# A change to a kernel

A Trainium2 kernel in Tile for eight cores. Each change is traced through the code before it is run; then its result is given, and at the end why.

## The inputs

From the reference program:

~~~python
kernel_name = 'mk_sandwich_d1_jaxref_r8_123417'
~~~

The reference program's inputs, by name, type and shape, before any split over the cores:

~~~text
L0_attn_X: bfloat16 [2, 1024, 128]
L0_attn_Wq: bfloat16 [128, 128]
L0_attn_Wv: bfloat16 [128, 128]
L0_attn_q_norm_w: bfloat16 [16, 8]
L0_attn_v_norm_w: bfloat16 [16, 8]
L0_ffn_Wqkv: bfloat16 [6, 128, 3072]
L0_ffn_q_scale: bfloat16 [6, 64]
L0_ffn_k_scale: bfloat16 [6, 64]
L0_ffn_Wo: bfloat16 [6, 1024, 128]
L0_ffn_ln_g: bfloat16 [6, 128]
L0_ffn_ln_b: bfloat16 [6, 128]
L0_ffn_W1: bfloat16 [6, 128, 682]
L0_ffn_b1: bfloat16 [6, 682]
L0_ffn_W2: bfloat16 [6, 341, 128]
L0_ffn_b2: bfloat16 [6, 128]
~~~

## The kernel

This version passes the check below. Parts that the changes do not touch are left out, as marked.

~~~python
import math
import ml_dtypes
import numpy as np
import concourse.bass as bass
from concourse import mybir
BF = mybir.dt.bfloat16
F32 = mybir.dt.float32
ALU = mybir.AluOpType
ACTF = mybir.ActivationFunctionType
AX = mybir.AxisListType
NCORES = 8
DEPTH = 6
T = 256
HALO = 32
NP = 8
INNER = 341
SET_EXP = "natural_log_exp_and_others"
SET_GELU = "gelu_and_others"
C24 = float(2.0**24)
def input_shard_spec():
    return {"L0_attn_X": ("core_a", ("core_b", "hbm"), None)}
def _consts():
    p = np.arange(128)
# ... lines 24 to 27 left out
    base = (half + 0.4 * 64) / (1.4 * 64)
    sgn = np.where(d < 32, 1.0, -1.0)
    c = {}
    c["ident"] = np.eye(128)
    c["cmat"] = np.eye(128) - 1.0 / 128
    c["odiv"] = np.full((128, 128), 1.0 / 128)
    c["perm"] = np.eye(128)[p ^ 32]
    c["oblk"] = (p[:, None] // 64 == np.arange(2)[None]).astype(float)
    ow = np.zeros((128, 4, 64))
    for w in range(4):
# ... lines 38 to 43 stand in the diff
        tr = (t - 112.0)[None]
        sc = base[:, None] ** (sign_pow * tr / 16.0)
        ang = theta[:, None] * tr
        return np.stack([np.cos(ang) * sc * mul, np.sin(ang) * sc * sgn[:, None] * mul], 1).reshape(128, -1)
    c["bq"] = tab(np.arange(0.0, T), 1.0, 8.0 * 4096)
    c["bk"] = tab(np.arange(-HALO * 1.0, T), -1.0, 4096.0)
    NEG = -1.0e30
    i = (p % 32)[:, None]
    kk = np.arange(64)[None]
    c["msA"] = np.where((kk >= i) & (kk <= i + 32), 0.0, NEG)
    kt = (p % 64)[:, None]
    it = np.arange(32)[None]
    mt = np.where((kt >= it) & (kt <= it + 32), 0.0, NEG)
    c["mtA"] = np.repeat(mt[:, None], 4, 1).reshape(128, 128)
    off, cols, arrs = {}, 0, []
    for k, v in c.items():
        off[k] = (cols, v.shape[1])
        cols += v.shape[1]
        arrs.append(v)
    main = np.concatenate(arrs, 1).astype(ml_dtypes.bfloat16)
    ms_first = np.where((p[:, None] < 32) & (kk < 32), NEG, c["msA"])
    mt_first = np.repeat(mt[:, None], 4, 1)
    mt_first[:, 0] = np.where(kt < 32, NEG, mt_first[:, 0])
    rank = []
    for r in range(NCORES):
        first = r % 4 == 0
        ms = ms_first if first else c["msA"]
        mtb = mt_first.reshape(128, 128) if first else c["mtA"]
        flag = np.full((128, 1), 0.0 if first else 1.0)
        pm = np.zeros((128, 8))
        for q in range(NCORES):
            if q // 4 == r // 4 and q < r:
                pm[:, q] = 1.0
# ... lines 77 to 82 stand in the diff
    V, S, G, PE = nc.vector, nc.scalar, nc.gpsimd, nc.tensor
    main_np, off, rank_np, identf_np = _consts()
    main_d = nc.inline_tensor(main_np, name="cmain")
    rank_d = nc.inline_tensor(rank_np, name="crank")
    identf_d = nc.inline_tensor(identf_np, name="cidentf")
    NM = main_np.shape[1]
    NR = rank_np.shape[2]
    groups = [list(range(NCORES))]
# ... lines 91 to 100 stand in the diff
        x0 = cp.tile([128, 2, 128], BF, name="x0")
        nc.sync.dma_start(out=x0[:], in_=ins["L0_attn_X"].rearrange("o (t p) d -> p (o t) d", p=128))
        cm = cp.tile([128, NM], BF, name="cm")
        nc.scalar.dma_start(out=cm[:], in_=main_d[:, :])
        wqv = cp.tile([128, 2, 128], BF, name="wqv")
        nc.sync.dma_start(out=wqv[:, 0, :], in_=ins["L0_attn_Wq"][:, :])
        nc.sync.dma_start(out=wqv[:, 1, :], in_=ins["L0_attn_Wv"][:, :])
        qvw = cp.tile([128, 2, 128], BF, name="qvw")
        nc.sync.dma_start(out=qvw[:, 0, :], in_=ins["L0_attn_q_norm_w"].rearrange("h d -> (h d)").partition_broadcast(128))
        nc.sync.dma_start(out=qvw[:, 1, :], in_=ins["L0_attn_v_norm_w"].rearrange("h d -> (h d)").partition_broadcast(128))
        rk = cp.tile([128, NR], BF, name="rk")
        nc.sync.dma_start(out=rk[:], in_=rank_d[bass.ds(pid_s, 1), :, :].rearrange("o p f -> p (o f)"))
        identf = cp.tile([128, 128], F32, name="identf")
        nc.sync.dma_start(out=identf[:], in_=identf_d[:, :])
        NV = 11 * 128
        rows = cp.tile([DEPTH, NV], BF, name="rows")
        G.memset(rows[:], 0.0)
# ... lines 118 to 125 left out
        wqkv, wo, w1, w2 = [], [], [], []
        for i in range(DEPTH):
            a = wp.tile([128, 3072], BF, name=f"wqkv{i}")
# ... lines 129 to 140 left out
        def C(k, lo=0, hi=None):
            o, n = off[k]
            return cm[:, o + lo : o + (n if hi is None else hi)]
        ident = C("ident")
        msB = rk[:, 0:64]
        mtB = rk[:, 64:192]
        eps = cp.tile([128, 2], F32, name="eps")
# ... lines 148 to 151 left out
        flag = rkf[:, 0:1]
        pm = rkf[:, 1:9]
        pre = [S.preload_act_table_set(SET_EXP)]
        def nosync(a, b, why="table order"):
            tc.add_manual_dep(a.ins, b.ins.name, mybir.DependencyInfo(mybir.DependencyClass.NoSync, mybir.DependencyReason.DATA), reason=why)
        def expact(*a, **k):
            r = S.activation(*a, **k)
            nosync(r, pre[0])
            return r
        def rsqrt(out, in_, scale=1.0, bias=None, tmp_shape=None, tag="rs"):
            t = sp.tile(tmp_shape, F32, name="rst" + tag)
            expact(t[:], in_, ACTF.Ln, scale=scale, **({} if bias is None else {"bias": bias}))
            expact(out, t[:], ACTF.Exp, scale=-0.5)
        vt = cp.tile([128, 11, DEPTH], F32, name="vt")
        vps = pp.tile([128, 11, 8], BF, name="vps", tag="ps")
# ... lines 167 to 169 left out
        def layernorm_nat(src, dst, mv_name):
            mv = sp.tile([128, 2, 2], F32, name="mv" + mv_name)
            for t in range(2):
                st = sp.tile([128, 6], F32, name="st" + mv_name)
                V.bn_stats(st[:], src[t])
                V.bn_aggr(mv[:, t, :], st[:])
            rs = sp.tile([128, 2, 1], F32, name="rs" + mv_name)
            rsqrt(rs[:], mv[:, :, 1:2], bias=eps[:, 0:1], tmp_shape=[128, 2, 1], tag="ln")
            for t in range(2):
                V.tensor_scalar(dst[t], src[t], mv[:, t, 0:1], rs[:, t, :], op0=ALU.subtract, op1=ALU.mult)
        kn = cp.tile([128, 2, 128], BF, name="kn")
        layernorm_nat([x0[:, t, :] for t in range(2)], [kn[:, t, :] for t in range(2)], "a")
        tps = pp.tile([128, 4, 128], BF, name="tps", tag="ps")
        for t in range(2):
            PE.transpose(tps[:, t, :], kn[:, t, :], ident)
            PE.transpose(tps[:, 2 + t, :], wqv[:, t, :], ident)
        tsb = cp.tile([128, 4, 128], BF, name="tsb")
        S.copy(tsb[:], tps[:])
        qvn = cp.tile([128, 2, 256], BF, name="qvn")
        qv = ps("qv")
        for t in range(2):
            PE.matmul(qv[:, 256 * t : 256 * t + 256], tsb[:, t, :], tsb[:, 2:4, :], start=True, stop=True)
        sq = sp.tile([128, 512], F32, name="sq0")
        S.square(sq[:], qv[:])
        ss0 = sp.tile([128, 64], F32, name="ss0")
        V.tensor_reduce(ss0[:], sq[:].rearrange("p (g e) -> p g e", e=8), axis=AX.X, op=ALU.add)
        rr0 = sp.tile([128, 64], F32, name="rr0")
        rsqrt(rr0[:], ss0[:], scale=0.125, bias=eps[:, 1:2], tmp_shape=[128, 64], tag="rms")
        qvf = sp.tile([128, 512], F32, name="qvf")
        V.tensor_tensor(qvf[:].rearrange("p (g e) -> p g e", e=8), qv[:].rearrange("p (g e) -> p g e", e=8), rr0[:].unsqueeze(2).to_broadcast([128, 64, 8]), op=ALU.mult)
        V.tensor_tensor(qvn[:], qvf[:].rearrange("p (t c) -> p t c", t=2), qvw[:].rearrange("p a b -> p (a b)").unsqueeze(1).to_broadcast([128, 2, 256]), op=ALU.mult)
        sps = ps("sps")
        for t in range(2):
            PE.matmul(sps[:, 128 * t : 128 * t + 128], kn[:, t, :], qvn[:, t, 128:256], start=True, stop=True)
        bmA = C("bm")
        sm = sp.tile([128, 2, 16, 8], F32, name="sm")
        V.tensor_tensor(sm[:], sps[:, 0:256].rearrange("p (t h e) -> p t h e", t=2, e=8), bmA.unsqueeze(1).unsqueeze(3).to_broadcast([128, 2, 16, 8]), op=ALU.mult)
# ... lines 207 to 218 stand in the diff
        qT = cp.tile([128, 2, 128], BF, name="qT")
        S.copy(qT[:], qtp[:])
        oloc = cp.tile([128, 2, 128], F32, name="oloc")
        for t in range(2):
            kv = sp.tile([128, 16, 8, 8], BF, name="kv")
            V.tensor_tensor(
                kv[:],
                kn[:, t, :].rearrange("p (h d) -> p h d", d=8).unsqueeze(3).to_broadcast([128, 16, 8, 8]),
                qvn[:, t, 128:256].rearrange("p (h e) -> p h e", e=8).unsqueeze(2).to_broadcast([128, 16, 8, 8]),
                op=ALU.mult,
            )
            for hh in range(2):
                cs = ps("cs")
                PE.matmul(cs[:], C("tri"), kv[:, 8 * hh : 8 * hh + 8].rearrange("p h d e -> p (h d e)"), start=True, stop=True)
                pr = sp.tile([128, 64, 8], F32, name="pr")
                V.tensor_tensor(pr[:], cs[:].rearrange("p (g e) -> p g e", e=8), qvn[:, t, 64 * hh : 64 * hh + 64].unsqueeze(2).to_broadcast([128, 64, 8]), op=ALU.mult)
                V.tensor_reduce(
                    oloc[:, t, 64 * hh : 64 * hh + 64].rearrange("p (h e) -> p h e", e=8),
                    pr[:].rearrange("p (h d) e -> p h e d", d=8),
                    axis=AX.X,
                    op=ALU.add,
                )
        gm = sp.tile([128, 8, 8], F32, name="gm")
        V.tensor_tensor(gm[:], gath[:], pm.unsqueeze(2).to_broadcast([128, 8, 8]), op=ALU.mult)
        car = sp.tile([128, 2, 8], F32, name="car")
        V.tensor_reduce(car[:, 0, :], gm[:].rearrange("p r e -> p e r"), axis=AX.X, op=ALU.add)
        V.tensor_tensor(car[:, 1, :], car[:, 0, :], sc[:, 0, :], op=ALU.add)
        cb = sp.tile([128, 2, 16, 8], BF, name="cb")
        V.tensor_tensor(cb[:], bmA.unsqueeze(1).unsqueeze(3).to_broadcast([128, 2, 16, 8]), car[:].unsqueeze(2).to_broadcast([128, 2, 16, 8]), op=ALU.mult)
        ocp = ps("ocp")
        for t in range(2):
            PE.matmul(ocp[:, 128 * t : 128 * t + 128], qT[:, t, :], cb[:, t].rearrange("p h e -> p (h e)"), start=True, stop=True)
        osum = sp.tile([128, 2, 128], F32, name="osum")
        V.tensor_tensor(osum[:], ocp[:, 0:256].rearrange("p (t c) -> p t c", t=2), oloc[:], op=ALU.add)
        oln = sp.tile([128, 2, 128], F32, name="oln")
        layernorm_nat([osum[:, t, :] for t in range(2)], [oln[:, t, :] for t in range(2)], "b")
        x1 = cp.tile([128, 2, 128], F32, name="x1")
        V.tensor_tensor(x1[:], oln[:], x0[:], op=ALU.add)
        xin = sp.tile([128, 2, 128], F32, name="xin")
        layernorm_nat([x1[:, t, :] for t in range(2)], [xin[:, t, :] for t in range(2)], "c")
        xtp = ps("xtp")
        for t in range(2):
# ... lines 261 to 508 stand in the diff
~~~

## The check

Each version is built for the chip and then run in the instruction-level simulator with its race detector on. The run must end, and the outputs must be finite and agree with the reference within bounds. A version can fail by a data race, a semaphore race, a deadlock, NaN or inf, wrong values, a read of memory that it has not written, or a refusal by the build. The simulator fills memory that was never written with NaN and refuses most reads of bytes that still belong to an earlier tile. Tile gives a tile its slot at its first write; tiles of one tag take their slots in the order in which the code first writes them, while other ready work may be reordered; a deadlock over slots is found when the kernel is built.

## Change 1, to the kernel above

~~~diff
--- before.py
+++ after.py
@@ -38,6 +38,14 @@
         ow[32 * w : 32 * w + 32, w, :] = 1.0
     c["ow"] = ow.reshape(128, 256)
     c["ndelta"] = -(p[:, None] % 32 == np.arange(32)[None]).astype(float)
+    s16 = np.zeros((128, 8, 16))
+    sbt = np.zeros((128, 8, 128))
+    for j in range(8):
+        for par in range(2):
+            s16[64 * par : 64 * par + 64, j, 2 * j + par] = 1.0
+            sbt[2 * j + par, j, 64 * par : 64 * par + 64] = 1.0
+    c["s16"] = s16.reshape(128, 128)
+    c["sbt"] = sbt.reshape(128, 1024)
     c["tri"] = (p[:, None] <= p[None]).astype(float)
     c["bm"] = (p[:, None] // 8 == np.arange(16)[None]).astype(float)
     def tab(t, sign_pow, mul):
@@ -77,6 +85,91 @@
         rank.append(np.concatenate([ms, mtb, flag, pm, np.zeros((128, 1))], 1))
     rank = np.stack(rank).astype(ml_dtypes.bfloat16)
     return main, off, rank, np.eye(128, dtype=np.float32)
+HOP = 170
+class _Val:
+    def __init__(self, tag=None, ap=None):
+        self.tag, self.ap, self.writers, self.refs, self.slot = tag, ap, [], 0, None
+class _Op:
+    __slots__ = ("eng", "cost", "fn", "deps", "succ", "vals", "prio", "left", "ready", "fin", "mode", "idx")
+class _Sched:
+    def __init__(self, slots):
+        self.ops, self.slots = [], slots
+    def op(self, eng, cost, fn, r=(), w=(), after=(), mode=0):
+        o = _Op()
+        o.eng, o.cost, o.fn, o.mode, o.idx = eng, cost, fn, mode, len(self.ops)
+        o.deps, o.succ, o.vals = set(), [], list(dict.fromkeys([*r, *w]))
+        for v in r:
+            o.deps.update(v.writers)
+        for v in w:
+            if v.tag is not None:
+                o.deps.update(v.writers)
+            v.writers.append(o)
+        o.deps.update(after)
+        for v in o.vals:
+            v.refs += 1
+        self.ops.append(o)
+        return o
+    def run(self):
+        for o in self.ops:
+            for d in o.deps:
+                d.succ.append(o)
+        for o in reversed(self.ops):
+            o.prio = o.cost + max([s.prio + (HOP if s.eng != o.eng else 0) for s in o.succ], default=0)
+            o.left, o.ready = len(o.deps), 0.0
+        free = {k: [(0.0, t) for t in v] for k, v in self.slots.items()}
+        lastref = {}
+        efree, emode = {}, {}
+        ready = [o for o in self.ops if not o.left]
+        done = 0
+        while done < len(self.ops):
+            best = None
+            cand = []
+            for o in ready:
+                t = max(o.ready, efree.get(o.eng, 0.0))
+                if o.mode != emode.get(o.eng, 0):
+                    t += 60
+                ok = True
+                for v in o.vals:
+                    if v.tag is not None and v.slot is None:
+                        if not free[v.tag]:
+                            ok = False
+                            break
+                        t = max(t, min(free[v.tag], key=lambda x: x[0])[0])
+                if ok:
+                    cand.append((t, o))
+            assert cand, "no schedulable operation: " + str([(k, len(v)) for k, v in free.items() if not v])
+            tmin = {}
+            for t, o in cand:
+                tmin[o.eng] = min(tmin.get(o.eng, 1e18), t)
+            eng = min(tmin, key=tmin.get)
+            t, o = max(((t, o) for t, o in cand if o.eng == eng and t <= tmin[eng] + 60), key=lambda x: (x[1].prio, -x[1].idx))
+            ready.remove(o)
+            for v in o.vals:
+                if v.tag is not None and v.slot is None:
+                    k = min(range(len(free[v.tag])), key=lambda q: free[v.tag][q][0])
+                    v.slot = free[v.tag].pop(k)[1]
+                    v.ap = v.slot
+            o.fn()
+            o.fin = t + o.cost
+            efree[o.eng] = o.fin
+            emode[o.eng] = o.mode
+            for v in o.vals:
+                v.refs -= 1
+                if v.tag is not None:
+                    lastref[id(v)] = max(lastref.get(id(v), 0.0), o.fin)
+                    if v.refs == 0:
+                        free[v.tag].append((lastref[id(v)] + HOP, v.slot))
+            for s in o.succ:
+                s.left -= 1
+                s.ready = max(s.ready, o.fin + (HOP if s.eng != o.eng else 0))
+                if not s.left:
+                    ready.append(s)
+            done += 1
+        return max(efree.values())
+def _act(n):
+    return 93 + 0.77 * n
+def _dve(n, fast=False):
+    return 68 + (0.52 if fast else 1.04) * n
 def kernel(tc, ins, outs):
     from contextlib import ExitStack
     nc = tc.nc
@@ -91,10 +184,25 @@
     with ExitStack() as es:
         cp = es.enter_context(tc.sbuf_pool(name="cp", bufs=1))
         wp = es.enter_context(tc.sbuf_pool(name="wp", bufs=1))
-        sp = es.enter_context(tc.sbuf_pool(name="sp", bufs=2))
-        pp = es.enter_context(tc.psum_pool(name="pp", bufs=8))
+        sp = es.enter_context(tc.sbuf_pool(name="sp", bufs=1))
+        es1 = es.enter_context(ExitStack())
+        pp = es1.enter_context(tc.psum_pool(name="pp", bufs=8))
         def ps(name="ps", dt=F32, n=512):
             return pp.tile([128, n], dt, name=name, tag="ps")
+        gath = cp.tile([128, 8, 8], F32, name="gath")
+        evx = [cp.tile([128, 8, 33], BF, name=f"evx{i}") for i in range(DEPTH)]
+        evy = [cp.tile([128, 8, 2], BF, name=f"evy{i}") for i in range(DEPTH)]
+        eo = cp.tile([128, 8, 256], BF, name="eo")
+        cc = es.enter_context(
+            tc.collective(
+                replica_groups=groups,
+                shared_outs=[gath[:], eo[:]] + [e[:] for e in evx] + [e[:] for e in evy],
+                sems=2 + 2 * DEPTH,
+            )
+        )
+        def gather(dst, src, k):
+            inc = cc.remote_dma_broadcast_einops(dst, src, remote_sem=cc.sems[k], repeat="R p f -> S p R f")
+            cc.wait_inc(cc.sems[k], inc, acquire=[dst])
         pid_s = nc.sync.partition_id()
         pid_v = nc.vector.partition_id()
         prev_v = nc.vector.snap((pid_v + 7) % 8)
@@ -207,12 +315,9 @@
         sc = cp.tile([128, 3, 8], F32, name="sc")
         V.tensor_reduce(sc[:, 0:2, :], sm[:].rearrange("p t h e -> p t e h"), axis=AX.X, op=ALU.add)
         V.tensor_tensor(sc[:, 2, :], sc[:, 0, :], sc[:, 1, :], op=ALU.add)
-        gath = cp.tile([128, 8, 8], F32, name="gath")
         send0 = cp.tile([128, 8], F32, name="send0")
         V.tensor_copy(send0[:], sc[:, 2, :])
-        with tc.collective(replica_groups=groups, shared_outs=[gath[:]], sems=1) as cc:
-            inc = cc.remote_dma_broadcast_einops(gath[:], send0[:], remote_sem=cc.sems[0], repeat="R p f -> S p R f")
-            cc.wait_inc(cc.sems[0], inc, acquire=[gath[:]])
+        gather(gath[:], send0[:], 0)
         qtp = pp.tile([128, 2, 128], BF, name="qtp", tag="ps")
         for t in range(2):
             PE.transpose(qtp[:, t, :], qvn[:, t, 0:128], ident)
@@ -261,248 +366,320 @@
             PE.transpose(xtp[:, 128 * t : 128 * t + 128], xin[:, t, :], identf[:])
         XT = sp.tile([128, T], F32, name="XT")
         V.tensor_copy(XT[:], xtp[:, 0:256])
-        last_gelu = [None]
-        def exchange_x(XT, i):
-            hx = sp.tile([128, 33], BF, name="hx")
-            V.tensor_copy(hx[:], XT[:, T - 33 : T])
-            ev = cp.tile([128, 8, 33], BF, name=f"evx{i}")
-            with tc.collective(replica_groups=groups, shared_outs=[ev[:]], sems=1) as cc:
-                inc = cc.remote_dma_broadcast_einops(ev[:], hx[:], remote_sem=cc.sems[0], repeat="R p f -> S p R f")
-                cc.wait_inc(cc.sems[0], inc, acquire=[ev[:]])
-            return ev
-        def exchange_y(YT, i):
-            hy = sp.tile([128, 2], BF, name="hy")
-            V.tensor_copy(hy[:], YT[:, T - 2 : T])
-            ev = cp.tile([128, 8, 2], BF, name=f"evy{i}")
-            with tc.collective(replica_groups=groups, shared_outs=[ev[:]], sems=1) as cc:
-                inc = cc.remote_dma_broadcast_einops(ev[:], hy[:], remote_sem=cc.sems[0], repeat="R p f -> S p R f")
-                cc.wait_inc(cc.sems[0], inc, acquire=[ev[:]])
-            return ev
-        def write_shift(XS, base, XT, lo, hi):
-            S.copy(XS[0:64, base + lo : base + hi], XT[0:64, lo:hi])
-            n = hi + 1 if hi < T else hi
-            V.tensor_copy(XS[64:128, base + lo + 1 : base + n], XT[64:128, lo : n - 1])
+        XT0 = cp.tile([128, T], F32, name="XT0")
+        V.tensor_copy(XT0[:], xtp[:, 0:256])
+        b1c = cp.tile([128, 6, DEPTH], F32, name="b1c")
+        lnb = cp.tile([128, DEPTH], BF, name="lnb")
+        V.tensor_copy(lnb[:], vt[:, 7, :])
+        CH = [128, 128, 85]
+        fb = pp.tile([128, 512], F32, name="fb", tag="ps")
+        V.memset(fb[:, 0 : 6 * DEPTH], 0.0)
         for i in range(DEPTH):
-            evx = exchange_x(XT, i)
-            XS = sp.tile([128, HALO + T], BF, name="XS")
-            write_shift(XS, HALO, XT, 128, T)
-            write_shift(XS, HALO, XT, 0, 128)
-            qtab = sp.tile([128, 2, T], BF, name="qtab")
-            ktab = sp.tile([128, 2, HALO + T], BF, name="ktab")
-            G.tensor_scalar(qtab[:], C("bq").rearrange("p (a t) -> p a t", a=2), vt[:, 9, i : i + 1], None, op0=ALU.mult)
-            G.tensor_scalar(ktab[:], C("bk").rearrange("p (a t) -> p a t", a=2), vt[:, 10, i : i + 1], None, op0=ALU.mult)
-            V.tensor_scalar(XS[0:64, 0:32], evx[0:64, bass.ds(prev_v, 1), 1:33].rearrange("p o f -> p (o f)"), flag[0:64], None, op0=ALU.mult)
-            V.tensor_scalar(XS[64:128, 0:33], evx[64:128, bass.ds(prev_v, 1), 0:33].rearrange("p o f -> p (o f)"), flag[64:128], None, op0=ALU.mult)
-            KH = sp.tile([128, NP, HALO + T], BF, name="KH")
-            QH = sp.tile([128, NP, T], BF, name="QH")
-            def qk(kind, lo, n):
+            for c in range(6):
+                n = CH[c % 3]
+                o = 341 * (c // 3) + 128 * (c % 3)
+                PE.matmul(fb[0:n, 6 * i + c : 6 * i + c + 1], w1[i][:, o : o + n], lnb[:, i : i + 1], start=True, stop=True, skip_group_check=True)
+            G.tensor_scalar(w1[i][:], w1[i][:], vt[:, 6, i : i + 1], None, op0=ALU.mult)
+        w1g = w1
+        V.tensor_tensor(b1c[:], fb[:, 0 : 6 * DEPTH].rearrange("p (i c) -> p c i", c=6), vt[:, 0:6, :], op=ALU.add)
+        es1.close()
+        pb = es.enter_context(tc.psum_pool(name="pb", bufs=1))
+        banks = [pb.tile([128, 512], F32, name=f"bank{k}") for k in range(8)]
+        def many(tag, n, shape, dt=BF):
+            return [cp.tile(shape, dt, name=f"{tag}_{k}") for k in range(n)]
+        sch = _Sched(
+            {
+                "ps": banks,
+                "qb": many("qb", 6, [128, 512]),
+                "sq": many("sq", 8, [128, 512]),
+                "t12": many("t12", 8, [128, 2, 512]),
+                "ssb": many("ssb", 4, [128, 128], F32),
+                "lt": many("lt", 4, [128, 128], F32),
+                "rn": many("rn", 4, [128, 128]),
+                "rbs": many("rbs", 5, [128, 512]),
+                "m": many("m", 3, [128, 8], F32),
+                "dm": many("dm", 4, [128, 8, 32]),
+                "pt": many("pt", 4, [128, 4, 4, 32]),
+                "rd": many("rd", 4, [128, 8]),
+                "oT": many("oT", 4, [128, 512]),
+                "csq": many("csq", 2, [128, T]),
+                "rst": many("rst", 2, [128, T], F32),
+                "rsf": many("rsf", 2, [128, T], F32),
+                "xn": many("xn", 2, [128, T]),
+                "gl": many("gl", 3, [128, T], F32),
+                "hT": many("hT", 2, [128, 3, T]),
+                "tab": many("tab", 2, [128, 2 * T + 2 * HALO + 2 * T]),
+            }
+        )
+        op = sch.op
+        Val = _Val
+        XSt = many("XS", 2, [128, HALO + T + 2])
+        YSt = many("YS", 2, [128, T + 2])
+        XTt = many("XT", 2, [128, T], F32)
+        YTt = many("YT", 2, [128, T], F32)
+        KHt = many("KH", 2, [128, NP, HALO + T])
+        QHt = many("QH", 2, [128, NP, T])
+        V2t = many("V2", 3, [128, 4, NP, 64])
+        for t_ in XSt:
+            G.memset(t_[0:64, HALO + T : HALO + T + 2], 0.0)
+        for t_ in YSt:
+            G.memset(t_[0:64, T : T + 2], 0.0)
+            V.memset(t_[64:128, T : T + 2], 0.0)
+        def layer(i, XT, vXT):
+            XS, YS, YT, KH, QH, XN = XSt[i % 2], YSt[i % 2], YTt[i % 2], KHt[i % 2], QHt[i % 2], XTt[i % 2]
+            vXSa, vXSb, vh = Val(), Val(), Val()
+            op("ACT", _act(T), lambda: S.copy(XS[0:64, HALO : HALO + T], XT[0:64, :]), r=[vXT], w=[vXSa])
+            op("DVE", 200, lambda: V.tensor_copy(XS[64:128, HALO + 1 : HALO + T + 1], XT[64:128, :]), r=[vXT], w=[vXSb])
+            vev = Val()
+            op("POOL", 100, lambda: None, r=[vXSa, vXSb], w=[vev])
+            vev2 = Val()
+            def sendx():
+                gather(evx[i][:], XS[:, HALO + T - HALO : HALO + T + 1], 2 + 2 * i)
+            op("POOL", 60, sendx, r=[vXSa, vXSb], w=[vev])
+            op("NET", 1500, lambda: None, r=[vev], w=[vev2])
+            def halo():
+                V.tensor_scalar(XS[0:64, 0:32], evx[i][0:64, bass.ds(prev_v, 1), 0:32].rearrange("p o f -> p (o f)"), flag[0:64], None, op0=ALU.mult)
+                V.tensor_scalar(XS[64:128, 0:33], evx[i][64:128, bass.ds(prev_v, 1), 0:33].rearrange("p o f -> p (o f)"), flag[64:128], None, op0=ALU.mult)
+            op("DVE", 250, halo, r=[vev2], w=[vh])
+            tab = Val("tab")
+            def mktab():
+                G.tensor_scalar(tab.ap[:, 0 : 2 * T], C("bq"), vt[:, 9, i : i + 1], None, op0=ALU.mult)
+                G.tensor_scalar(tab.ap[:, 2 * T :], C("bk"), vt[:, 10, i : i + 1], None, op0=ALU.mult)
+            op("POOL", 3200, mktab, w=[tab])
+            vH = {}
+            def qk(kind, lo, n, xdeps, g):
                 wofs = 0 if kind == "q" else 1024
-                tab_ = qtab if kind == "q" else ktab
                 tb = 0 if kind == "q" else HALO
                 dst = QH if kind == "q" else KH
                 hp = min(512 // n, NP)
+                N = hp * n
                 rhs = XS[:, HALO + lo : HALO + lo + n]
-                ss = pp.tile([128, 16], F32, name="ss", tag="ps")
-                t12s = []
+                ss = Val("ps")
+                us = []
                 for h0 in range(0, NP, hp):
-                    pj = ps("pj")
-                    pjv = pj[:, 0 : hp * n]
-                    for j in range(hp):
-                        c0 = wofs + 128 * (h0 + j)
-                        PE.matmul(pj[:, j * n : j * n + n], wqkv[i][:, c0 : c0 + 128], rhs, start=True, stop=True)
-                    qb = sp.tile([128, hp, n], BF, name=f"qb{n}", bufs=4)
-                    S.copy(qb[:], pjv.rearrange("p (j n) -> p j n", n=n))
-                    sqb = sp.tile([128, hp, n], BF, name=f"sqb{n}", bufs=4)
-                    G.tensor_tensor(sqb[:], qb[:], qb[:], op=ALU.mult)
-                    t12 = sp.tile([128, 2, hp, n], BF, name=f"t12{n}", bufs=4)
-                    V.tensor_tensor(
-                        t12[:],
-                        qb[:].unsqueeze(1).to_broadcast([128, 2, hp, n]),
-                        tab_[:, :, tb + lo : tb + lo + n].unsqueeze(2).to_broadcast([128, 2, hp, n]),
-                        op=ALU.mult,
-                    )
-                    t12s.append(t12)
-                    for j in range(hp):
-                        PE.matmul(ss[0:n, 2 * (h0 + j) : 2 * (h0 + j) + 2], sqb[:, j, :], C("oblk"), start=True, stop=True)
-                ssb = sp.tile([128, 16], F32, name="ssb", bufs=4)
-                V.tensor_scalar(ssb[0:n], ss[0:n], 1e-24, None, op0=ALU.max)
-                rn = sp.tile([128, 16], BF, name="rn", bufs=4)
-                lt = sp.tile([128, 16], F32, name="lt", bufs=4)
-                expact(lt[0:n], ssb[0:n], ACTF.Ln, scale=C24)
-                expact(rn[0:n], lt[0:n], ACTF.Exp, scale=-0.5)
-                for hi_, h0 in enumerate(range(0, NP, hp)):
-                    rb = ps("rb")
-                    for j in range(hp):
+                    pj, qb, sq, t12 = Val("ps"), Val("qb"), Val("sq"), Val("t12")
+                    def proj(pj=pj, h0=h0):
+                        for j in range(hp):
+                            c0 = wofs + 128 * (h0 + j)
+                            PE.matmul(pj.ap[:, j * n : j * n + n], wqkv[i][:, c0 : c0 + 128], rhs, start=True, stop=True)
+                    op("PE", hp * max(56, 0.43 * n), proj, r=xdeps, w=[pj])
+                    op("ACT", _act(N), lambda qb=qb, pj=pj: S.copy(qb.ap[:, 0:N], pj.ap[:, 0:N]), r=[pj], w=[qb])
+                    op("POOL", 2.1 * N + 50, lambda qb=qb, sq=sq: G.tensor_tensor(sq.ap[:, 0:N], qb.ap[:, 0:N], qb.ap[:, 0:N], op=ALU.mult), r=[qb], w=[sq])
+                    def mt12(t12=t12, qb=qb):
+                        if kind == "q":
+                            tv = tab.ap[:, 0 : 2 * T].rearrange("p (a t) -> p a t", a=2)
+                        else:
+                            tv = tab.ap[:, 2 * T :].rearrange("p (a t) -> p a t", a=2)
+                        V.tensor_tensor(
+                            t12.ap[:, :, 0:N].rearrange("p a (j n) -> p a j n", n=n),
+                            qb.ap[:, 0:N].rearrange("p (j n) -> p j n", n=n).unsqueeze(1).to_broadcast([128, 2, hp, n]),
+                            tv[:, :, tb + lo : tb + lo + n].unsqueeze(2).to_broadcast([128, 2, hp, n]),
+                            op=ALU.mult,
+                        )
+                    op("DVE", _dve(2 * N, True), mt12, r=[qb, tab], w=[t12])
+                    def mss(sq=sq, h0=h0):
+                        for j in range(hp):
+                            jj = h0 + j
+                            PE.matmul(ss.ap[0:16, 0:n], C("s16", 16 * jj, 16 * jj + 16), sq.ap[:, j * n : j * n + n], start=(jj == 0), stop=(jj == NP - 1), skip_group_check=True)
+                    op("PE", hp * max(56, 0.43 * n), mss, r=[sq], w=[ss])
+                    us.append((h0, t12))
+                ssb, lt, rn = Val("ssb"), Val("lt"), Val("rn")
+                op("DVE", _dve(n), lambda: V.tensor_scalar(ssb.ap[0:16, 0:n], ss.ap[0:16, 0:n], 1e-24, None, op0=ALU.max), r=[ss], w=[ssb])
+                op("ACT", _act(n), lambda: expact(lt.ap[0:16, 0:n], ssb.ap[0:16, 0:n], ACTF.Ln, scale=C24), r=[ssb], w=[lt])
+                op("ACT", _act(n), lambda: expact(rn.ap[0:16, 0:n], lt.ap[0:16, 0:n], ACTF.Exp, scale=-0.5), r=[lt], w=[rn])
+                for h0, t12 in us:
+                    rb, rbs, rot = Val("ps"), Val("rbs"), Val("ps")
+                    def mrb(rb=rb, h0=h0):
+                        for j in range(hp):
+                            jj = h0 + j
+                            PE.matmul(rb.ap[:, j * n : j * n + n], C("sbt", 128 * jj, 128 * jj + 128)[0:16], rn.ap[0:16, 0:n], start=True, stop=True)
+                    op("PE", hp * max(56, 0.43 * n), mrb, r=[rn], w=[rb])
+                    e = op("ACT", _act(N), lambda rb=rb, rbs=rbs: S.copy(rbs.ap[:, 0:N], rb.ap[:, 0:N]), r=[rb], w=[rbs])
+                    def mrot(rot=rot, t12=t12):
+                        PE.matmul(rot.ap[:, 0:N], ident, t12.ap[:, 0, 0:N], start=True, stop=False)
+                        PE.matmul(rot.ap[:, 0:N], C("perm"), t12.ap[:, 1, 0:N], start=False, stop=True)
+                    op("PE", 0.86 * N, mrot, r=[t12, rbs], w=[rot])
+                    vo = Val()
+                    def fin(rot=rot, rbs=rbs, h0=h0):
+                        V.tensor_tensor(
+                            dst[:, h0 : h0 + hp, tb + lo : tb + lo + n],
+                            rot.ap[:, 0:N].rearrange("p (j n) -> p j n", n=n),
+                            rbs.ap[:, 0:N].rearrange("p (j n) -> p j n", n=n),
+                            op=ALU.mult,
+                        )
+                    op("DVE", _dve(N), fin, r=[rot, rbs], w=[vo])
+                    vH.setdefault(g, []).append(vo)
+            xd = [vXSa, vXSb]
+            qk("k", 128, 128, xd, "kA")
+            qk("q", 128, 128, xd, "qA")
+            qk("k", 0, 128, [*xd, vh], "kB")
+            qk("q", 0, 128, [*xd, vh], "qB")
+            qk("k", -HALO, HALO, [vh], "kh")
+            wv = wqkv[i][:, 2048:3072].rearrange("p (j a d) -> p j a d", a=2, d=64)
+            def vproj(ph, V2):
+                vs = []
+                for w in range(4):
+                    vp, vv = Val("ps"), Val()
+                    c0 = 128 * ph + 32 * w
+                    def mv(vp=vp, c0=c0):
                         for par in range(2):
-                            h = 2 * (h0 + j) + par
-                            PE.matmul(rb[64 * par : 64 * par + 64, j * n : j * n + n], rn[0:n, h : h + 1].to_broadcast([n, 64]), ident[0:n, 0:n], start=True, stop=True)
-                    rbs = sp.tile([128, hp * n], BF, name=f"rbs{n}", bufs=4)
-                    S.copy(rbs[:], rb[:, 0 : hp * n])
-                    rot = ps("rot")
-                    t12 = t12s[hi_]
-                    PE.matmul(rot[:, 0 : hp * n], ident, t12[:, 0].rearrange("p j n -> p (j n)"), start=True, stop=False)
-                    PE.matmul(rot[:, 0 : hp * n], C("perm"), t12[:, 1].rearrange("p j n -> p (j n)"), start=False, stop=True)
-                    V.tensor_tensor(
-                        dst[:, h0 : h0 + hp, tb + lo : tb + lo + n],
-                        rot[:, 0 : hp * n].rearrange("p (j n) -> p j n", n=n),
-                        rbs[:].rearrange("p (j n) -> p j n", n=n),
-                        op=ALU.mult,
-                    )
-            def vproj(ph):
-                v2 = sp.tile([128, 4, NP, 64], BF, name="v2")
-                wv = wqkv[i][:, 2048:3072].rearrange("p (j a d) -> p j a d", a=2, d=64)
-                for w in range(4):
-                    c0 = 128 * ph + 32 * w
-                    vp = ps("vp")
-                    for par in range(2):
-                        PE.matmul(vp[64 * par : 64 * par + 64, :], XS[:, c0 : c0 + 64], wv[:, :, par, :], start=True, stop=True)
-                    S.copy(v2[:, w].rearrange("p j d -> p (j d)"), vp[:])
-                return v2
-            def attn(ph, v2):
+                            PE.matmul(vp.ap[64 * par : 64 * par + 64, :], XS[:, c0 : c0 + 64], wv[:, :, par, :], start=True, stop=True)
+                    op("PE", 440, mv, r=xd if c0 else [*xd, vh], w=[vp])
+                    op("ACT", _act(512), lambda vp=vp, w=w: S.copy(V2[:, w].rearrange("p j d -> p (j d)"), vp.ap[:]), r=[vp], w=[vv])
+                    vs.append(vv)
+                return vs
+            def attn(ph, V2, vs, qd, kd):
                 q0 = 128 * ph
                 ms = C("msA") if ph else msB
-                mt = (C("mtA") if ph else mtB).rearrange("p (w t) -> p w t", w=4)
-                m = sp.tile([128, 8, 2], F32, name="m")
+                mt = C("mtA") if ph else mtB
+                dms = []
                 for par in range(2):
-                    s_ = ps("s")
-                    PE.matmul(s_[:], ident, ms.unsqueeze(1).to_broadcast([128, 8, 64]), start=True, stop=False, skip_group_check=True)
-                    for j in range(NP):
-                        for w in range(4):
-                            PE.matmul(
-                                s_[32 * w : 32 * w + 32, 64 * j : 64 * j + 64],
-                                QH[64 * par : 64 * par + 64, j, q0 + 32 * w : q0 + 32 * w + 32],
-                                KH[64 * par : 64 * par + 64, j, q0 + 32 * w : q0 + 32 * w + 64],
-                                start=False,
-                                stop=True,
-                                skip_group_check=True,
-                            )
-                    V.tensor_reduce(m[:, :, par], s_[:].rearrange("p (j k) -> p j k", k=64), axis=AX.X, op=ALU.max)
-                dm = sp.tile([128, 2, 8, 32], BF, name="dm")
-                G.tensor_tensor(
-                    dm[:].rearrange("p a j t -> p j a t"),
-                    m[:].unsqueeze(3).to_broadcast([128, 8, 2, 32]),
-                    C("ndelta").unsqueeze(1).unsqueeze(1).to_broadcast([128, 8, 2, 32]),
-                    op=ALU.mult,
-                )
-                pt = sp.tile([128, 8, 4, 32], BF, name="pt")
-                for wb in range(2):
-                    st = ps("st")
-                    stv = st[:].rearrange("p (w j t) -> p w j t", w=2, j=8)
-                    PE.matmul(st[:], ident, mt[:, 2 * wb : 2 * wb + 2].unsqueeze(2).to_broadcast([128, 2, 8, 32]), start=True, stop=False, skip_group_check=True)
-                    for w in range(2):
-                        for par in range(2):
-                            PE.matmul(
-                                st[64 * par : 64 * par + 64, 256 * w : 256 * w + 256],
-                                C("ow", 64 * (2 * wb + w), 64 * (2 * wb + w) + 64),
-                                dm[:, par].rearrange("p j t -> p (j t)"),
-                                start=False,
-                                stop=False,
-                                skip_group_check=True,
-                            )
-                    for w in range(2):
-                        ww = 2 * wb + w
+                    s_, m, dm = Val("ps"), Val("m"), Val("dm")
+                    def msc(s_=s_, par=par):
+                        PE.matmul(s_.ap[:], ident, ms.unsqueeze(1).to_broadcast([128, 8, 64]), start=True, stop=False, skip_group_check=True)
                         for j in range(NP):
-                            for par in range(2):
+                            for w in range(4):
                                 PE.matmul(
-                                    stv[64 * par : 64 * par + 64, w, j, :],
-                                    KH[64 * par : 64 * par + 64, j, q0 + 32 * ww : q0 + 32 * ww + 64],
-                                    QH[64 * par : 64 * par + 64, j, q0 + 32 * ww : q0 + 32 * ww + 32],
+                                    s_.ap[32 * w : 32 * w + 32, 64 * j : 64 * j + 64],
+                                    QH[64 * par : 64 * par + 64, j, q0 + 32 * w : q0 + 32 * w + 32],
+                                    KH[64 * par : 64 * par + 64, j, q0 + 32 * w : q0 + 32 * w + 64],
                                     start=False,
                                     stop=True,
                                     skip_group_check=True,
                                 )
-                    expact(pt[:, :, 2 * wb : 2 * wb + 2, :].rearrange("p j w t -> p w j t"), stv, ACTF.Exp)
-                den = pp.tile([128, 16], F32, name="den", tag="ps")
-                for j in range(NP):
-                    PE.matmul(den[:, 2 * j : 2 * j + 2], pt[:, j].rearrange("p w t -> p (w t)"), C("oblk"), start=True, stop=True)
-                rd = sp.tile([128, 16], F32, name="rd")
-                V.reciprocal(rd[:], den[:])
-                rdb = sp.tile([128, 16], BF, name="rdb")
-                V.tensor_copy(rdb[:], rd[:])
-                oT = sp.tile([128, 8, 128], BF, name="oT")
-                for jb in range(2):
-                    rb = ps("rb2")
-                    for j in range(4):
-                        for par in range(2):
-                            h = 2 * (4 * jb + j) + par
-                            PE.matmul(rb[64 * par : 64 * par + 64, 128 * j : 128 * j + 128], rdb[:, h : h + 1].to_broadcast([128, 64]), ident, start=True, stop=True)
-                    rbs = sp.tile([128, 512], BF, name="rbs2")
-                    S.copy(rbs[:], rb[:])
-                    ov = ps("ov")
-                    for j in range(4):
+                    op("PE", 560, msc, r=[*qd, *kd], w=[s_], mode=1)
+                    op("DVE", 598, lambda s_=s_, m=m: V.tensor_reduce(m.ap[:], s_.ap[:].rearrange("p (j k) -> p j k", k=64), axis=AX.X, op=ALU.max), r=[s_], w=[m])
+                    def mdm(m=m, dm=dm):
+                        G.tensor_tensor(
+                            dm.ap[:],
+                            m.ap[:].unsqueeze(2).to_broadcast([128, 8, 32]),
+                            C("ndelta").unsqueeze(1).to_broadcast([128, 8, 32]),
+                            op=ALU.mult,
+                        )
+                    op("POOL", 560, mdm, r=[m], w=[dm])
+                    dms.append(dm)
+                yp = Val("ps")
+                for u in range(2):
+                    st, pt = Val("ps"), Val("pt")
+                    def mst(st=st, u=u):
+                        stv = st.ap[:].rearrange("p (j w t) -> p j w t", j=4, w=4)
+                        PE.matmul(st.ap[:], ident, mt.unsqueeze(1).to_broadcast([128, 4, 128]), start=True, stop=False, skip_group_check=True)
                         for w in range(4):
                             for par in range(2):
                                 PE.matmul(
-                                    ov[64 * par : 64 * par + 64, 128 * j + 32 * w : 128 * j + 32 * w + 32],
-                                    v2[64 * par : 64 * par + 64, w, 4 * jb + j, :],
-                                    pt[64 * par : 64 * par + 64, 4 * jb + j, w, :],
-                                    start=True,
-                                    stop=True,
+                                    stv[64 * par : 64 * par + 64, :, w, :],
+                                    C("ow", 64 * w, 64 * w + 64),
+                                    dms[par].ap[:, 4 * u : 4 * u + 4, :],
+                                    start=False,
+                                    stop=False,
                                     skip_group_check=True,
                                 )
-                    V.tensor_tensor(oT[:, 4 * jb : 4 * jb + 4, :].rearrange("p j t -> p (j t)"), ov[:], rbs[:], op=ALU.mult)
-                yp = pp.tile([128, 128], F32, name="yp", tag="ps")
-                for j in range(NP):
-                    PE.matmul(yp[:], wo[i][:, j, :], oT[:, j, :], start=(j == 0), stop=(j == NP - 1))
-                V.tensor_tensor(YT[:, q0 : q0 + 128], yp[:], XT[:, q0 : q0 + 128], op=ALU.add)
-            YT = sp.tile([128, T], F32, name="YT")
-            YS = sp.tile([128, T], BF, name="YS")
-            qk("k", 128, 128)
-            qk("k", 0, 128)
-            qk("q", 128, 128)
-            v2 = vproj(1)
-            attn(1, v2)
-            evy = exchange_y(YT, i)
-            write_shift(YS, 0, YT, 128, T)
-            qk("k", -32, 32)
-            qk("q", 0, 128)
-            v2 = vproj(0)
-            attn(0, v2)
-            write_shift(YS, 0, YT, 0, 128)
-            V.tensor_scalar(YS[64:128, 0:1], evy[64:128, bass.ds(prev_v, 1), 1:2].rearrange("p o f -> p (o f)"), flag[64:128], None, op0=ALU.mult)
-            cps = ps("cps")
-            PE.matmul(cps[:, 0:T], C("cmat"), YS[:], start=True, stop=True)
-            csq = sp.tile([128, T], BF, name="csq")
-            S.square(csq[:], cps[:, 0:T])
-            vps_ = ps("vps")
-            PE.matmul(vps_[:, 0:T], C("odiv"), csq[:], start=True, stop=True)
-            rs = sp.tile([128, T], F32, name="rsf")
-            rsqrt(rs[:], vps_[:, 0:T], bias=eps[:, 0:1], tmp_shape=[128, T], tag="ffn")
-            xh = sp.tile([128, T], F32, name="xh")
-            V.tensor_tensor(xh[:], cps[:, 0:T], rs[:], op=ALU.mult)
-            xn = sp.tile([128, T], BF, name="xn")
-            V.tensor_scalar(xn[:], xh[:], vt[:, 6, i : i + 1], vt[:, 7, i : i + 1], op0=ALU.mult, op1=ALU.add)
-            hT = sp.tile([128, 3, T], BF, name="hT")
-            CH = [128, 128, 85]
+                        for w in range(4):
+                            for j in range(4):
+                                for par in range(2):
+                                    PE.matmul(
+                                        stv[64 * par : 64 * par + 64, j, w, :],
+                                        KH[64 * par : 64 * par + 64, 4 * u + j, q0 + 32 * w : q0 + 32 * w + 64],
+                                        QH[64 * par : 64 * par + 64, 4 * u + j, q0 + 32 * w : q0 + 32 * w + 32],
+                                        start=False,
+                                        stop=True,
+                                        skip_group_check=True,
+                                    )
+                    op("PE", 1000, mst, r=[*dms, *qd, *kd], w=[st], mode=1)
+                    op("ACT", _act(512), lambda st=st, pt=pt: expact(pt.ap[:].rearrange("p j w t -> p (j w t)"), st.ap[:], ACTF.Exp), r=[st], w=[pt])
+                    den, rd, rb, rbs, ov, oT = Val("ps"), Val("rd"), Val("ps"), Val("rbs"), Val("ps"), Val("oT")
+                    def mden(den=den, pt=pt):
+                        for j in range(4):
+                            PE.matmul(den.ap[:, 2 * j : 2 * j + 2], pt.ap[:, j].rearrange("p w t -> p (w t)"), C("oblk"), start=True, stop=True)
+                    op("PE", 100, mden, r=[pt], w=[den])
+                    def mrd(den=den, rd=rd):
+                        with nc.allow_low_precision("probability weights are bf16"):
+                            V.reciprocal(rd.ap[:], den.ap[:, 0:8])
+                    op("DVE", 115, mrd, r=[den], w=[rd])
+                    def mrb(rb=rb, rd=rd):
+                        for j in range(4):
+                            for par in range(2):
+                                PE.matmul(rb.ap[64 * par : 64 * par + 64, 128 * j : 128 * j + 128], rd.ap[:, 2 * j + par : 2 * j + par + 1].to_broadcast([128, 64]), ident, start=True, stop=True)
+                    op("PE", 440, mrb, r=[rd], w=[rb])
+                    op("ACT", _act(512), lambda rb=rb, rbs=rbs: S.copy(rbs.ap[:], rb.ap[:]), r=[rb], w=[rbs])
+                    def mav(ov=ov, pt=pt, u=u):
+                        for j in range(4):
+                            for w in range(4):
+                                for par in range(2):
+                                    PE.matmul(
+                                        ov.ap[64 * par : 64 * par + 64, 128 * j + 32 * w : 128 * j + 32 * w + 32],
+                                        V2[64 * par : 64 * par + 64, w, 4 * u + j, :],
+                                        pt.ap[64 * par : 64 * par + 64, j, w, :],
+                                        start=True,
+                                        stop=True,
+                                        skip_group_check=True,
+                                    )
+                    op("PE", 700, mav, r=[pt, *vs], w=[ov], mode=1)
+                    op("DVE", _dve(512), lambda oT=oT, ov=ov, rbs=rbs: V.tensor_tensor(oT.ap[:], ov.ap[:], rbs.ap[:], op=ALU.mult), r=[ov, rbs], w=[oT])
+                    def mwo(oT=oT, u=u):
+                        for j in range(4):
+                            PE.matmul(yp.ap[:, 0:128], wo[i][:, 4 * u + j, :], oT.ap[:, 128 * j : 128 * j + 128], start=(u + j == 0), stop=(u + j == 4), skip_group_check=True)
+                    op("PE", 240, mwo, r=[oT], w=[yp])
+                vy = Val()
+                op("DVE", _dve(128), lambda: V.tensor_tensor(YT[:, q0 : q0 + 128], yp.ap[:, 0:128], XT[:, q0 : q0 + 128], op=ALU.add), r=[yp], w=[vy])
+                vys = Val()
+                op("ACT", _act(128), lambda: S.copy(YS[0:64, q0 : q0 + 128], YT[0:64, q0 : q0 + 128]), r=[vy], w=[vys])
+                op("DVE", 140, lambda: V.tensor_copy(YS[64:128, q0 + 1 : q0 + 129], YT[64:128, q0 : q0 + 128]), r=[vy], w=[vys])
+                return vy, vys
+            VA, VB = V2t[(2 * i) % 3], V2t[(2 * i + 1) % 3]
+            vA = vproj(1, VA)
+            vyA, vysA = attn(1, VA, vA, vH["qA"], vH["kA"] + vH["kB"])
+            vs1, vs2 = Val(), Val()
+            op("POOL", 60, lambda: gather(evy[i][:], YS[:, T : T + 2], 3 + 2 * i), r=[vysA], w=[vs1])
+            op("NET", 1500, lambda: None, r=[vs1], w=[vs2])
+            vB = vproj(0, VB)
+            vyB, vysB = attn(0, VB, vB, vH["qB"], vH["kB"] + vH["kh"])
+            vyh = Val()
+            op("DVE", 90, lambda: V.tensor_scalar(YS[64:128, 0:1], evy[i][64:128, bass.ds(prev_v, 1), 0:1].rearrange("p o f -> p (o f)"), flag[64:128], None, op0=ALU.mult), r=[vs2], w=[vyh])
+            cps, csq, vps, rst, rsf, xn = Val("ps"), Val("csq"), Val("ps"), Val("rst"), Val("rsf"), Val("xn")
+            op("PE", 110, lambda: PE.matmul(cps.ap[:, 0:T], C("cmat"), YS[:, 0:T], start=True, stop=True), r=[vysA, vysB, vyh], w=[cps])
+            op("ACT", _act(T), lambda: S.square(csq.ap[:], cps.ap[:, 0:T]), r=[cps], w=[csq])
+            op("PE", 110, lambda: PE.matmul(vps.ap[:, 0:T], C("odiv"), csq.ap[:], start=True, stop=True), r=[csq], w=[vps])
+            op("ACT", _act(T) + 90, lambda: expact(rst.ap[:], vps.ap[:, 0:T], ACTF.Ln, bias=eps[:, 0:1]), r=[vps], w=[rst])
+            op("ACT", _act(T), lambda: expact(rsf.ap[:], rst.ap[:], ACTF.Exp, scale=-0.5), r=[rst], w=[rsf])
+            op("DVE", _dve(T), lambda: V.tensor_tensor(xn.ap[:], cps.ap[:, 0:T], rsf.ap[:], op=ALU.mult), r=[cps, rsf], w=[xn])
+            hT, zp, lastg = Val("hT"), Val("ps"), None
             for c in range(3):
                 n = CH[c]
-                gp = ps("gp")
-                PE.matmul(gp[0:n, 0:T], w1[i][:, 341 + 128 * c : 341 + 128 * c + n], xn[:], start=True, stop=True)
-                gl = sp.tile([128, T], F32, name="gl")
-                lg = S.activation(gl[0:n], gp[0:n, 0:T], ACTF.Gelu, bias=vt[0:n, 3 + c, i : i + 1])
-                ap_ = ps("ap")
-                PE.matmul(ap_[0:n, 0:T], w1[i][:, 128 * c : 128 * c + n], xn[:], start=True, stop=True)
-                V.scalar_tensor_tensor(hT[0:n, c, :], ap_[0:n, 0:T], vt[0:n, c, i : i + 1], gl[0:n], op0=ALU.add, op1=ALU.mult)
-            pre[0] = S.preload_act_table_set(SET_EXP)
-            nosync(pre[0], lg)
-            zp = ps("zp")
-            for c in range(3):
-                n = CH[c]
-                PE.matmul(zp[:, 0:T], w2[i][0:n, c, :], hT[0:n, c, :], start=(c == 0), stop=(c == 2))
-            XT = sp.tile([128, T], F32, name="XT")
-            V.scalar_tensor_tensor(XT[:], zp[:, 0:T], vt[:, 8, i : i + 1], YT[:], op0=ALU.add, op1=ALU.add)
-        otp = ps("otp")
-        for t in range(2):
-            PE.transpose(otp[:, 128 * t : 128 * t + 128], XT[:, 128 * t : 128 * t + 128], identf[:])
+                ga, gl = Val("ps"), Val("gl")
+                def mg(ga=ga, c=c, n=n):
+                    PE.matmul(ga.ap[0:n, 0:T], w1g[i][:, 341 + 128 * c : 341 + 128 * c + n], xn.ap[:], start=True, stop=True)
+                    PE.matmul(ga.ap[0:n, T : 2 * T], w1g[i][:, 128 * c : 128 * c + n], xn.ap[:], start=True, stop=True)
+                op("PE", 220, mg, r=[xn], w=[ga])
+                def mgl(ga=ga, gl=gl, c=c, n=n):
+                    lg[0] = S.activation(gl.ap[0:n], ga.ap[0:n, 0:T], ACTF.Gelu, bias=b1c[0:n, 3 + c, i : i + 1])
+                lastg = op("ACT", _act(T) + 90, mgl, r=[ga], w=[gl])
+                vhc = Val()
+                op("DVE", _dve(T) + 90, lambda ga=ga, gl=gl, c=c, n=n: V.scalar_tensor_tensor(hT.ap[0:n, c, :], ga.ap[0:n, T : 2 * T], b1c[0:n, c, i : i + 1], gl.ap[0:n], op0=ALU.add, op1=ALU.mult), r=[ga, gl], w=[vhc, hT])
+                op("PE", 110, lambda c=c, n=n: PE.matmul(zp.ap[:, 0:T], w2[i][0:n, c, :], hT.ap[0:n, c, :], start=(c == 0), stop=(c == 2)), r=[vhc, hT], w=[zp])
+            def reload():
+                pre[0] = S.preload_act_table_set(SET_EXP)
+                nosync(pre[0], lg[0])
+            if i < DEPTH - 1 or True:
+                rl = op("ACT", 1283, reload, after=[lastg])
+            vXN = Val()
+            op("DVE", _dve(T) + 60, lambda: V.scalar_tensor_tensor(XN[:], zp.ap[:, 0:T], vt[:, 8, i : i + 1], YT[:], op0=ALU.add, op1=ALU.add), r=[zp, vyA, vyB], w=[vXN])
+            return XN, vXN, rl
+        lg = [None]
+        XTc, vXT = XT0, Val()
+        for i in range(DEPTH):
+            XTc, vXT, _ = layer(i, XTc, vXT)
+        sch.run()
+        xt_last = XTc
+        otp = banks[0]
+        for t in range(2):
+            PE.transpose(otp[:, 128 * t : 128 * t + 128], xt_last[:, 128 * t : 128 * t + 128], identf[:])
         xo = sp.tile([128, 2, 128], F32, name="xo")
         V.tensor_copy(xo[:].rearrange("p t d -> p (t d)"), otp[:, 0:256])
         yo = sp.tile([128, 2, 128], F32, name="yo")
         layernorm_nat([xo[:, t, :] for t in range(2)], [yo[:, t, :] for t in range(2)], "d")
         ob = cp.tile([128, 256], BF, name="ob")
         V.tensor_tensor(ob[:], yo[:].rearrange("p t d -> p (t d)"), x1[:].rearrange("p t d -> p (t d)"), op=ALU.add)
-        eo = cp.tile([128, 8, 256], BF, name="eo")
-        with tc.collective(replica_groups=groups, shared_outs=[eo[:]], sems=1) as cc:
-            inc = cc.remote_dma_broadcast_einops(eo[:], ob[:], remote_sem=cc.sems[0], repeat="R p f -> S p R f")
-            cc.wait_inc(cc.sems[0], inc, acquire=[eo[:]])
+        gather(eo[:], ob[:], 1)
         od = outs[0].rearrange("b l d -> (b l) d").rearrange("(r t p) d -> p r t d", r=8, t=2, p=128)
         nc.sync.dma_start(out=od, in_=eo[:].rearrange("p r (t d) -> p r t d", t=2))
~~~

### Trace

**Step 1. Hunks in order.**
- Constants: `s16` [128,128] and `sbt` [128,1024] join `main`.
- `_Sched`: a Python list scheduler that decides the order in which instructions are written. `_Val` carries tags and slots.
- Pools: `sp` drops to `bufs=1`; `pp` moves under `es1`. One collective now stays open, with 14 semaphores and `gath`, `eo`, `evx`, `evy` declared up front.
- `gath`: the first exchange becomes `gather(..., 0)`.
- Layers: `XT0`, `b1c`, `lnb` and `fb` are added. `w1` is scaled in place, `pp` closes, and `pb` makes eight fixed banks. The body becomes `op(...)` closures over XS, YS, KH, QH, V2 and tagged slots.
- Tail: `otp = banks[0]`, and `gather(eo[:], ob[:], 1)`.

**Step 2. Constants and norm matmuls.** `s16` slice j has 16 columns, with ones at 2j+par. The matmul gives `ss[0:16, n]`, started at `jj == 0` and stopped at 7. Its two halves are ordered because `ss` is tagged: `o.deps.update(v.writers)`. The slot belongs to that value until `ssb` reads it, so no other `start` clears its bits. `sbt[2j+par, j, ...]` with K=16 broadcasts row 2j+par to 64 partitions. Correct.

**Step 3. Folding the LN weight.** For c=0..2 the weight offset is 0,128,256; for c=3..5 it is 341,469,597. Both match the later slices. The `fb` matmuls each start, which clears bits and not data, so earlier columns survive. The in-place product on `w1[i]` follows its matmuls in code order. W1ᵀb plus the old bias is the right fold. The memset of `fb` is fp32 on VectorE, which the Trainium skill's PSUM page allows.

**Step 4. Semaphores.** The indices are 0, 1, 2+2i and 3+2i. For i=0 they are 2 and 3; for i=5, 12 and 13. That is 14 distinct, each used by one `gather`, whose send precedes its wait. No shared count appears.

**Step 5. Space, in padded bytes per partition.** The visible `cp` singles with the exchange buffers come to 27232 (`cm` 6784, `eo` 4096, `evx` 3264). Weights are 6 × 10336 = 62016, taking `wo` as 2048, `w1` as 1376 and `w2` as 768 from their uses. Scheduler slots come to 68064. XS, YS, XT, YT, KH, QH and V2 give 36096. `sp` gives about 17376. The total is 210784 against about 208 KiB. It fits by about 2 KiB, although the sizes in the left-out lines cannot be checked.

**Step 6. XS geometry.** Own data goes to `XS[0:64, HALO : HALO + T]`, columns 32..287, and `XS[64:128, HALO + 1 : HALO + T + 1]`, columns 33..288. The memset covers only lower columns 288..289. The halo writes lower 0..31 and `XS[64:128, 0:33]`, upper 0..32. Upper column 32, holding X[-1], therefore has one writer: `halo`. The send takes columns 256..288, all written. Its 33 columns line up with the halo destinations.

**Step 7. Who reads upper column 32?**
- `qk("q", 0, ...)` and `qk("k", 0, ...)` read from column 32 and list `vh`. Closed.
- `qk("k", -HALO, ...)` reads columns 0..31 and lists `vh`. Closed.
- `qk` at 128 starts at column 160. Closed.
- `vproj(1)` starts at 128. Closed.
- `vproj(0)`: the read is `XS[:, c0 : c0 + 64]` with `c0 = 32 * w`. At w=0 it covers 0..63 and has `vh`. At w=1, c0=32 and it covers 32..95, including upper column 32. The dependency is `r=xd if c0 else [*xd, vh]`, so c0=32 gets only `xd`, without `vh`. At w=2 and 3 the columns begin at 64 and 96.

So w=1 lacks an edge on the only writer of a column that it reads. Whether it is written ahead of `halo` depends on the schedule.

**Step 8. Layer 0 by the scheduler's clock.** At t=0 the ready operations are the six `mktab` on POOL and the two XS copies. POOL takes layer 0's `mktab` at 0 and is held until 3200. The ACT copy ends at about 290 and the DVE copy at 200. `sendx` becomes ready at about 460, but POOL is not free until 3200. It then ends no earlier than 3260; `NET` adds 170 + 1500, and another hop follows, so `halo` cannot be picked before about 5100.

PE becomes ready at about 460. Four projections at 224 run to about 1356. `vproj(1)` is four at 440, to about 3116. The `mss` operations need `sq`, which needs POOL after 3200, and scores need QH and KH. PE's ready candidates near 3116 are thus `vproj(0)` w=1..3.

Is a bank available? Eight have been handed out, but the first `pj` copy runs on ACT at about 854..1341 and returns its bank at about 1511. w=1 is the first of its group by index or priority. It is picked near 3116, well before `halo`. If `vproj(0)` outranked `vproj(1)`, it would be earlier still.

**Step 9. What the machine does.** The matmul is written ahead of `halo`. Tile follows the order in which the code writes accesses, so it makes the later halo write wait for the read and cannot invert them. On layer 0, XS_0 is a fresh `cp` tile; nothing has written partitions 64..127 of column 32. The stationary operand contains those bytes, filled with NaN. V2 row 0 of each parity half for w=1 becomes NaN, and `mav` carries it into `ov`, since even a zero weight times NaN is NaN.

**Step 10. Remaining places.** YS upper columns 256..257 are covered by the memset and the ph=1 copy, and upper column 0 by `vyh` before `cps`. `mwo` starts only at u+j=0 and stops at u=1, j=3. Parity reuse of KH, QH and YT is separated by XN, which depends on both attention halves. `rd` is bf16 under the low-precision allowance. `m` and `dm` are SBUF, so GpSimd touches no PSUM. The `assert cand` slot question (nine `t12` units against eight slots) leaves at most one group incomplete, so it shows no certain stall.

**Step 11. Weighing.** The missing `vh` edge at c0=32 follows from the printed costs on layer 0 and is met early, before any later stale-value effect. The expected failure is a matmul reading XS bytes never written. NaN in the output would be its consequence if the read itself were not reported.

Verdict before the run: it reads memory that it has not written, or goes out of bounds (chance of passing: 8 in 100).

### Result

The version read memory that it had not written, or went out of bounds.

~~~text
concourse.bass_interp.WorkerFailure: Worker process crashed during simulation: 1 (exit code 1), 2 (exit code 1), 3 (exit code 1), 4 (exit code 1), 5 (exit code 1), 6 (exit code 1), 7 (exit code 1), 8 (exit code 1)
Worker 1 raised RuntimeError: Attempt to read data for sbuf tensor XS_0_486 (id: 172) accessed memory that's partially uninitialized
(The other workers' errors are in this exception's `raised`, and on stderr.)
~~~

## Trying a fix

Step 7 found this fault and step 8 its order. `XS_0_486` is layer 0's `XS` tile; its unwritten part is column 32 of partitions 64 to 127, read by `vproj(0)` at c0=32 under `r=xd if c0 else [*xd, vh]`. That read needs the `vh` edge.

~~~diff
--- before.py
+++ after.py
@@ -525,5 +525,5 @@
                         for par in range(2):
                             PE.matmul(vp.ap[64 * par : 64 * par + 64, :], XS[:, c0 : c0 + 64], wv[:, :, par, :], start=True, stop=True)
-                    op("PE", 440, mv, r=xd if c0 else [*xd, vh], w=[vp])
+                    op("PE", 440, mv, r=xd if c0 > HALO else [*xd, vh], w=[vp])
                     op("ACT", _act(512), lambda vp=vp, w=w: S.copy(V2[:, w].rearrange("p j d -> p (j d)"), vp.ap[:]), r=[vp], w=[vv])
                     vs.append(vv)
~~~

With `c0 > HALO`, the windows at 0 and 32 are written after `halo`, and those from 64 on do not reach column 32. The other readers of halo columns already list `vh`. The patch allocates nothing, but it changes the scheduler's order, so a slot stall is possible. The run stopped in layer 0, so a later fault may still be hidden. The printed edges and value ranges otherwise hold, which makes a pass likely. Chance of passing: 77 in 100.

The patched version passed the check.

The run confirms the missing edge and a schedulable order with it; the patched version was not run on a chip, and layer order beyond this edge was not tested separately. The patch cures the fault. It gives up only the early start of the `c0` = 32 projection before `halo`; the printed code shows no other place to mend. One correction, to "its unwritten part is column 32": columns 0..31 also await `halo`.

## Why change 1 failed

The rule that decides the case comes from the stated check and the message: bytes must be written before they are read.

In the kernel before the change, the `XS[64:128, 0:33]` write stands in program order before every `vproj`, so these lines needed no declared edge.

A chip could compute wrong values too (not run): the code feeds pre-halo bytes into V2, and on layer 2 `XS_0` would still hold layer 0's value.

The trace in hindsight. The verdict before the run was right. Steps 7 and 8 decided it, and both hold in what they conclude.

Step 8's bound for `halo`, "about 5100", counts the 60 of `sendx` but not the 100 of the empty POOL operation that also writes `vev`. With both, the bound is 3360 + 170 + 1500 + 170 = 5200, which only strengthens the conclusion.

Step 5's total of 210784 takes some sizes from their uses. That the failing version got as far as simulation settles that it fits, and that the nine `t12` units against eight slots raised no `assert cand`. The patched version passed with its changed edge as well.

To carry over. When a hand-written scheduler replaces program order with declared dependencies, compute for each read slice its full column range on every partition half and check that each write it needs is listed, directly or through a chain of listed dependencies. A copy shifted by one column moves the boundary at which the halo is needed.
